# A change to a kernel

A Trainium2 kernel in Tile for eight cores. Each change is traced through the code before it is run; then its result is given, and at the end why.

## The inputs

From the reference program:

~~~python
kernel_name = 'mk_audio_tower_d1_tok_audfeat256_r4_b3420e'
~~~

The reference program's inputs, by name, type and shape, before any split over the cores:

~~~text
x: bfloat16 [64, 256, 128]
L0_tok_filt: bfloat16 [8, 128]
L0_tok_W_k: bfloat16 [1024, 64]
L0_tok_b_k: bfloat16 [64]
L0_attn_x_mix: bfloat16 [6, 64]
L0_attn_W_r: bfloat16 [64, 64]
L0_attn_W_k: bfloat16 [64, 64]
L0_attn_W_v: bfloat16 [64, 64]
L0_attn_W_o: bfloat16 [64, 64]
L0_attn_A_w: bfloat16 [64, 64]
L0_attn_B_w: bfloat16 [64, 64]
L0_attn_b_w: bfloat16 [64]
L0_attn_A_a: bfloat16 [64, 64]
L0_attn_B_a: bfloat16 [64, 64]
L0_attn_b_a: bfloat16 [64]
L0_attn_A_g: bfloat16 [64, 128]
L0_attn_B_g: bfloat16 [128, 64]
L0_attn_k_k: bfloat16 [64]
L0_attn_k_a: bfloat16 [64]
L0_attn_r_k: bfloat16 [64]
L0_attn_gn_w: bfloat16 [64]
L0_attn_gn_b: bfloat16 [64]
L0_ffn_gamma: bfloat16 [64]
L0_ffn_beta: bfloat16 [64]
L0_ffn_Wr: bfloat16 [64, 8]
L0_ffn_br: bfloat16 [8]
L0_ffn_W1: bfloat16 [8, 64, 128]
L0_ffn_b1: bfloat16 [8, 128]
L0_ffn_W2: bfloat16 [8, 128, 64]
L0_ffn_b2: bfloat16 [8, 64]
~~~

## The kernel

This version passes the check below. Parts that the changes do not touch are left out, as marked.

~~~python
import numpy as np
import ml_dtypes
import concourse.bass as bass
from concourse import mybir
F32 = mybir.dt.float32
F16 = mybir.dt.float16
BF16 = mybir.dt.bfloat16
I32 = mybir.dt.int32
U16 = mybir.dt.uint16
ACT = mybir.ActivationFunctionType
OP = mybir.AluOpType
DECAY_SCALE = -0.6065306597126334
KSH = 56.0 * float(np.log(2.0))
NLEV = 7
def _bc(ap, dim, n):
    shape = list(ap.shape)
    shape[dim] = n
    return ap.broadcast_to(shape)
def input_shard_spec():
    return {"x": (("core_a", "core_b", "hbm"), None, None)}
def _consts():
    i = np.arange(128)
    ident = np.eye(128)
    half = (i[:, None] // 64) == (i[None, :] // 64)
    cblk = np.eye(128) - half / 64.0
    tri = (i[:, None] <= i[None, :]) * 1.0
    avg2 = np.zeros((128, 2))
# ... lines 28 to 32 left out
    cdup = np.tile(c64, (2, 2))
    idup = np.tile(np.eye(64), (2, 2))
# ... lines 35 to 47 left out
def kernel(tc, ins, outs):
# ... lines 49 to 54 left out
    A = lambda n: ins["L0_attn_" + n]
    Fn = lambda n: ins["L0_ffn_" + n]
    x = ins["x"]
    SHARE = {"he0": ("big", 2), "he1": ("big", 2)}
    for a, b in (("og", "t1"), ("sqo", "sqk"), ("sqh", "sqk"), ("h2s", "asb"), ("yg", "tw"), ("repa", "rep"),
                 ("repo", "rep"), ("reph", "rep"), ("gt6", "gt"), ("gt7", "gt"), ("svb", "gt"), ("sq", "sqk"), ("repk", "sgt")):
        SHARE[a] = (b, 1)
    for j in range(8):
        SHARE[f"zs{j // 4}{j % 4}"] = ("zs", 3)
    for j, a in enumerate(("Vt", "ksb", "kf", "gsb")):
        SHARE[f"zq{j}"] = (a, 1)
    with tc.sbuf_pool(name="const", bufs=1) as cp, tc.sbuf_pool(name="work", bufs=1) as work, tc.psum_pool(
        name="ps0", bufs=3
    ) as pp0, tc.psum_pool(name="ps1", bufs=3) as pp1, tc.psum_pool(name="ps2", bufs=2) as pp2:
        pools = [pp0, pp1, pp2]
        def psq(q, shape, dt=F32):
            return pools[q].tile(shape, dt, name=f"ps{q}", tag=f"ps{q}")
        def ctile(shape, dt, name):
            return cp.tile(shape, dt, name=name)
        xtok = [ctile([128, 2, 4, 128], BF16, f"xtok{q}") for q in range(2)]
        def xload(q, eng):
            for hh in range(2):
                eng.dma_start(
                    out=xtok[q][:, hh], in_=x[4 * hh + 2 * q : 4 * hh + 2 * q + 2, :, :].flatten().rearrange("(p f) -> p f", p=128)
                )
        identb = ctile([128, 128], BF16, "identb")
        wk = ctile([128, 8, 64], BF16, "wk")
        filt = ctile([8, 128], BF16, "filt")
        cpk = ctile([128, pack.shape[1]], F16, "cpk")
        NBIG = 7
        ident, cblk, tri, ones128, blkc, cdup, idup = (cpk[:, 128 * k : 128 * k + 128] for k in range(NBIG))
        avg2f = cpk[:, 128 * NBIG : 128 * NBIG + 2]
        d8 = cpk[0:64, 128 * NBIG + 2 : 128 * NBIG + 10]
        wall = ctile([64, 8, 64], BF16, "wall")
        aat = ctile([64, 64], BF16, "aat")
        ba = ctile([64, 64], BF16, "ba")
        bsrc = ctile([64, 5, 64], BF16, "bsrc")
        mk = ctile([128, 512 + 64 * NLEV], U16, "mk")
        xload(0, nc.sync)
        nc.scalar.dma_start(out=identb[:], in_=c_id[:, :])
        nc.scalar.dma_start(out=wk[:], in_=ins["L0_tok_W_k"][:, :].rearrange("(f d) k -> d f k", f=8))
        nc.scalar.dma_start(out=filt[:], in_=ins["L0_tok_filt"][:, :])
        xload(1, nc.sync)
        nc.scalar.dma_start(out=cpk[:], in_=c_pack[:, :])
        nc.sync.dma_start(out=wall[:, 2], in_=A("W_k")[:, :])
        nc.sync.dma_start(out=wall[:, 1], in_=A("A_w")[:, :])
        nc.sync.dma_start(out=wall[:, 3], in_=A("W_v")[:, :])
        nc.sync.dma_start(out=aat[:], in_=A("A_a")[:, :])
        nc.sync.dma_start(out=ba[:], in_=A("B_a")[:, :])
        nc.sync.dma_start(out=wall[:, 0], in_=A("W_r")[:, :])
        nc.sync.dma_start(out=wall[:, 6:8], in_=A("A_g")[:, :].rearrange("k (g m) -> k g m", g=2))
        nc.sync.dma_start(out=bsrc[:, 0], in_=A("B_w")[:, :])
        nc.sync.dma_start(out=bsrc[:, 1:3], in_=A("B_g")[:, :].rearrange("(g k) m -> k g m", g=2))
        nc.sync.dma_start(out=bsrc[:, 3], in_=A("W_o")[:, :])
        nc.sync.dma_start(out=mk[:], in_=c_mask[:, :])
        NA = 9
        vrowa = ctile([NA, 128], BF16, "vrowa")
        vb = lambda ap: _bc(ap.unsqueeze(1), 1, 2)
        mix = A("x_mix")
        nc.gpsimd.dma_start(out=vrowa[0:4, :], in_=vb(mix[0:4, :]))
        nc.gpsimd.dma_start(out=vrowa[4:6, :], in_=vb(mix[3:5, :]))
        nc.gpsimd.dma_start(out=vrowa[6:8, :], in_=vb(_bc(mix[5:6, :], 0, 2)))
        nc.gpsimd.dma_start(out=vrowa[8:9, :], in_=vb(ins["L0_tok_b_k"][:].unsqueeze(0)))
        VN = [A("b_a"), A("k_k"), A("k_a"), A("r_k"), A("gn_w"), A("gn_b"), Fn("gamma"), Fn("beta")]
        NV = len(VN)
        vrow = ctile([NV, 128], BF16, "vrow")
        for k, v in enumerate(VN):
            nc.gpsimd.dma_start(out=vrow[k : k + 1, :], in_=vb(v[:].unsqueeze(0)))
        V_BA, V_KK, V_KA, V_RK, V_GW, V_GB, V_GAM, V_BET = range(NV)
        bwrow = ctile([128, 128], BF16, "bwrow")
        nc.gpsimd.dma_start(out=bwrow[:], in_=_bc(_bc(A("b_w")[:].unsqueeze(0).unsqueeze(1), 0, 128), 1, 2))
        w1 = ctile([128, 8, 128], BF16, "w1")
        w2 = ctile([128, 8, 64], BF16, "w2")
# ... lines 128 to 131 left out
        b2r = ctile([64, 64], BF16, "b2r")
        xT = [ctile([128, 2, 520], BF16, f"xT{q}") for q in range(2)]
        Asb = [work.tile([128, 4, 8, 128], F16, name=f"Asb{q}", tag=f"big_{q}", bufs=2) for q in range(2)]
        Esb = [[[ctile([128, 4, 128], F16, f"Esb{q}{hh}_{n}") for n in range(NLEV)] for hh in range(2)] for q in range(2)]
        XX = [[ctile([128, 1152], F16, f"XX{q}{hh}") for hh in range(2)] for q in range(2)]
        S0 = [ctile([128, 2, 128], BF16, f"S0{q}") for q in range(2)]
        E2 = [ctile([128, 4, 130], BF16, f"E2{q}") for q in range(2)]
        hs = [ctile([128, 2, 258], F16, f"hs{q}") for q in range(2)]
        hcp = [ctile([128, 512], F16, f"hcp{q}") for q in range(2)]
        xnb = [ctile([128, 512], F16, f"xn{q}") for q in range(2)]
        ygs_ = [ctile([128, 512], F16, f"ygs{q}") for q in range(2)]
        c2 = lambda t: t[:, 0:496].rearrange("p (a b) -> p a b", a=2)
        ysb = [[ctile([128, 4, 64], BF16, f"ysb{q}{hh}") for hh in range(2)] for q in range(2)]
        wbd = ctile([128, 2, 8, 128], F16, "wbd")
        bd = ctile([128, 5, 128], F16, "bd")
        kc = ctile([128, 2], F32, "kc")
        nc.vector.memset(xT[0][:, :, 512:520], 0.0)
        nc.vector.memset(xT[1][:, :, 512:520], 0.0)
        nc.vector.memset(kc[:, 0:1], KSH)
        nc.vector.memset(kc[:, 1:2], -KSH)
        for q in range(2):
            nc.vector.memset(hs[q][:, :, 0:1], 0.0)
        act0 = ctile([128, 1], F32, "act0")
        nc.scalar.activation(act0[:], kc[:, 0:1], ACT.Tanh)
        nc.vector.memset(wbd[:], 0.0)
        nc.vector.memset(bd[:], 0.0)
        id8 = work.tile([128, 512], F16, name="id8", tag="ygb_1", bufs=1)
        v8 = lambda t: t.rearrange("p (k i) -> p k i", i=128)
        def fill(q, hh):
            eng = nc.vector if q == 0 else nc.gpsimd
            if hh == 0 and q == 0:
                nc.vector.tensor_copy(v8(id8[:]), _bc(identb[:].unsqueeze(1), 1, 4))
            for w in range(2):
                eng.tensor_copy(XX[q][hh][:, 512 * w : 512 * w + 512], id8[:])
            if q == 1:
                for m in range(1, 4):
                    nc.gpsimd.memset(Asb[1][:, m, 4 * hh : 4 * hh + 4], 0.0)
            for n in range(NLEV):
                eng.tensor_copy(Esb[q][hh][n][:], v8(id8[:]))
        filtT = ctile([128, 8], BF16, "filtT")
        wc = ctile([128, 8, 64], F16, "wc")
        def xtrans(q):
            for hh in range(2):
                tp = psq(q, [128, 4, 128], BF16)
                for j in range(4):
                    nc.tensor.transpose(tp[:, j], xtok[q][:, hh, j], identb[:])
                dst = xT[q][:, hh, 0:512].rearrange("d (p j) -> d j p", j=4)
                if hh == 0:
                    nc.vector.tensor_copy(dst, tp[:])
                else:
                    nc.scalar.copy(dst, tp[:])
        fps = psq(1, [128, 8], BF16)
        nc.tensor.transpose(fps[:], filt[:], identb[0:8, 0:8])
        nc.vector.tensor_copy(filtT[:], fps[:])
        nc.vector.tensor_tensor(out=wc[:], in0=wk[:], in1=_bc(filtT[:].unsqueeze(2), 2, 64), op=OP.mult)
        xtrans(0)
        avg2 = ctile([128, 2], BF16, "avg2")
        vec8 = ctile([128, NA], F32, "vec8")
        h_ = [work.tile([128, 512], F16, name=f"h_{q}", tag=f"h_{q}", bufs=1) for q in range(2)]
        def conv(q):
            hp = psq(q, [128, 512])
            for hh in range(2):
                for f in range(8):
                    nc.tensor.matmul(
                        hp[64 * hh : 64 * hh + 64], lhsT=wc[:, f], rhs=xT[q][:, hh, f : f + 512],
                        start=(f == 0), stop=(f == 7),
                    )
            if q == 0:
                vps8 = psq(2, [128, NA], BF16)
                nc.tensor.transpose(vps8[:], vrowa[:], identb[0:NA, 0:NA])
                nc.vector.tensor_copy(vec8[:], vps8[:])
            nc.scalar.activation(h_[q][:], hp[:], ACT.Relu, bias=vec8[:, 8:9])
            nc.gpsimd.tensor_copy(c2(hcp[q]), h_[q][:].rearrange("p (a b) -> p a b", a=2)[:, :, 0:248])
        conv(0)
        aps = psq(2, [64, 64], BF16)
        nc.tensor.transpose(aps[:], aat[:], identb[0:64, 0:64])
        aaT = ctile([64, 64], BF16, "aaT")
        nc.scalar.copy(aaT[:], aps[:])
        abps = psq(2, [64, 64])
        nc.tensor.matmul(abps[:], lhsT=aaT[:], rhs=ba[:], start=True, stop=True)
        vcab = ctile([64, 2, 64], F16, "vcab")
        nc.scalar.copy(vcab[:, 1], abps[:])
        nc.vector.tensor_copy(avg2[:], avg2f)
        rm = ctile([64, 2], F32, "rm")
        nc.vector.reduce_sum(rm[:, 0:1], wall[:, 3], axis=mybir.AxisListType.X)
        nc.vector.tensor_scalar(rm[:, 0:1], rm[:, 0:1], -1.0 / 64, None, OP.mult)
        nc.vector.tensor_scalar(vcab[:, 0], wall[:, 3], rm[:, 0:1], None, OP.add)
        wm = ctile([64, 2, 8, 64], F16, "wm")
        for lo, hi, src in ((0, 4, wall[:, 0:4]), (4, 6, vcab[:]), (6, 8, wall[:, 6:8])):
            nc.vector.tensor_tensor(
                out=wm[:, 1, lo:hi], in0=src, in1=_bc(vec8[0:64, lo:hi].unsqueeze(2), 2, 64), op=OP.mult
            )
            nc.vector.tensor_sub(wm[:, 0, lo:hi], src, wm[:, 1, lo:hi])
        vec = ctile([128, NV], F32, "vec")
        nkk = ctile([128, 4], F32, "nkk")
        col = lambda k: vec[:, k : k + 1]
        bsf = ctile([64, 5, 64], F16, "bsf")
        rkbd = ctile([128, 128], F16, "rkbd")
        ident32 = ctile([128, 128], F32, "ident32")
        def prep1():
            for d in range(2):
                wps = psq(2, [128, 8, 64])
                nc.tensor.matmul(
                    wps[:].rearrange("p a b -> p (a b)"), lhsT=cdup[0:64], rhs=wm[:, d].rearrange("p a b -> p (a b)"),
                    start=True, stop=True,
                )
                nc.vector.tensor_copy(wbd[0:64, d, :, 0:64], wps[0:64])
                nc.scalar.copy(wbd[64:128, d, :, 64:128], wps[64:128])
        def prep2():
            vps = psq(2, [128, NV], BF16)
            nc.tensor.transpose(vps[:], vrow[:], identb[0:NV, 0:NV])
            nc.vector.tensor_copy(vec[:], vps[:])
            nc.vector.tensor_scalar(nkk[:, 0:1], col(V_KK), -1.0, None, OP.mult)
            nc.vector.tensor_scalar(nkk[:, 1:2], col(V_KA), -0.5, 1.0, OP.mult, OP.add)
            nc.vector.tensor_scalar(nkk[:, 2:3], col(V_KA), 0.5, None, OP.mult)
            nc.vector.tensor_scalar(nkk[:, 3:4], col(V_BA), 0.5, None, OP.mult)
            nc.vector.reduce_sum(rm[:, 1:2], bsrc[:, 3], axis=mybir.AxisListType.X)
            nc.vector.tensor_scalar(rm[:, 1:2], rm[:, 1:2], -1.0 / 64, None, OP.mult)
            nc.vector.tensor_copy(bsf[:, 0:4], bsrc[:, 0:4])
            nc.vector.tensor_scalar(bsf[:, 4], bsrc[:, 3], rm[:, 1:2], None, OP.add)
            bps_ = psq(2, [128, 5, 64])
            nc.tensor.matmul(
                bps_[:].rearrange("p a b -> p (a b)"), lhsT=idup[0:64], rhs=bsf[:].rearrange("p a b -> p (a b)"),
                start=True, stop=True,
            )
            nc.vector.tensor_copy(bd[0:64, :, 0:64], bps_[0:64])
            nc.scalar.copy(bd[64:128, :, 64:128], bps_[64:128])
            nc.vector.tensor_copy(ident32[:], ident)
            nc.gpsimd.tensor_scalar(rkbd[:], blkc, col(V_RK), 0.0, OP.mult, OP.add)
        for q in range(2):
            nc.gpsimd.memset(Asb[q][:, 0], 0.0)
            nc.gpsimd.memset(S0[q][:], 0.0)
            nc.gpsimd.memset(E2[q][:, :, 0:1], 2.0**56)
        for m in range(1, 4):
            nc.gpsimd.memset(Asb[0][:, m], 0.0)
        for hh in range(2):
            sl = slice(64 * hh, 64 * hh + 64)
            nc.gpsimd.dma_start(out=w1[sl], in_=Fn("W1")[:, :, :].rearrange("e d h -> d e h"))
            nc.gpsimd.dma_start(out=wr[sl], in_=Fn("Wr")[:, :])
            nc.gpsimd.memset(w1bd[64 - 64 * hh : 128 - 64 * hh, hh], 0.0)
        nc.gpsimd.dma_start(out=w2[:], in_=Fn("W2")[:, :, :].rearrange("e h d -> h e d"))
        nc.gpsimd.dma_start(out=b1r[:], in_=Fn("b1")[:, :])
        nc.gpsimd.dma_start(out=brb[:], in_=_bc(Fn("br")[:].unsqueeze(0), 0, 128))
        nc.gpsimd.dma_start(out=b2r[:], in_=_bc(Fn("b2")[:, :].unsqueeze(0), 0, 8))
        for q in range(2):
            for t in (hcp[q], xnb[q], ygs_[q]):
                nc.gpsimd.memset(t[:, 496:512], 0.0)
        ffn = []
        def ffn_prep():
            for hh in range(2):
                sl = slice(64 * hh, 64 * hh + 64)
                nc.gpsimd.tensor_scalar(w1bd[sl, hh], w1[sl], vec[sl, V_GAM : V_GAM + 1], 0.0, OP.mult, OP.add)
            betb = ctile([128, 1], BF16, "betb")
            nc.vector.tensor_copy(betb[:], col(V_BET))
            bps = psq(2, [128, 8])
            for e in range(8):
                nc.tensor.matmul(bps[:, e : e + 1], lhsT=w1[0:64, e], rhs=betb[0:64], start=True, stop=True)
            b1ps = psq(2, [128, 8], BF16)
            nc.tensor.transpose(b1ps[:], b1r[:], identb[0:8, 0:8])
            b1s = ctile([128, 8], F32, "b1s")
            nc.vector.tensor_copy(b1s[:], b1ps[:])
            b1c = ctile([128, 8], F32, "b1c")
            nc.vector.tensor_tensor(out=b1c[:], in0=bps[:], in1=b1s[:], op=OP.add)
            betf = ctile([64, 128], BF16, "betf")
            nc.vector.tensor_copy(betf[:], _bc(betb[0:64], 1, 128))
            rps = psq(2, [128, 8])
            nc.tensor.matmul(rps[:], lhsT=betf[:], rhs=wr[0:64], start=True, stop=True)
            brc = ctile([128, 8], F32, "brc")
            nc.vector.tensor_tensor(out=brc[:], in0=rps[:], in1=brb[:], op=OP.add)
            wrbd = ctile([128, 2, 8], F16, "wrbd")
            nc.gpsimd.memset(wrbd[:], 0.0)
            for hh in range(2):
                sl = slice(64 * hh, 64 * hh + 64)
                nc.gpsimd.tensor_scalar(wrbd[sl, hh], wr[sl], vec[sl, V_GAM : V_GAM + 1], 0.0, OP.mult, OP.add)
            b2p = ctile([64, 8, 64], F16, "b2p")
            nc.gpsimd.tensor_tensor(
                out=b2p[:], in0=_bc(b2r[:].unsqueeze(1), 1, 8), in1=_bc(d8.unsqueeze(2), 2, 64), op=OP.mult
            )
            ffn.append((b1c, brc, wrbd, b2p))
        def stream(q):
            def ps(shape, dt=F32):
                return psq(q, shape, dt)
            def wt(shape, dt, name):
                tag, n = SHARE.get(name, (name, 1))
                return work.tile(shape, dt, name=f"{name}_{q}", tag=f"{tag}_{q}", bufs=n)
            def rsqrt_bc(sq, scale, eps, op, nm, wide=False):
                st = ps([128, 4, 2])
                for c in range(4):
                    nc.tensor.matmul(st[:, c], lhsT=sq[:, 128 * c : 128 * c + 128], rhs=avg2[:], start=True, stop=True)
                xx = wt([128, 8], F32, "nx" + nm)
                yy = wt([128, 8], F32, "ny" + nm)
                tt = wt([128, 8], F32, "nt" + nm)
                uu = wt([128, 8], F32, "nu" + nm)
                nc.vector.tensor_scalar(xx[:], st[:].rearrange("p a b -> p (a b)"), scale, eps, OP.mult, op)
                nc.vector.tensor_scalar(yy[:].bitcast(I32), xx[:].bitcast(I32), -0.5, 1597463007.0, OP.mult, OP.add)
                nc.vector.tensor_mul(tt[:], yy[:], yy[:])
                nc.vector.tensor_mul(tt[:], tt[:], xx[:])
                nc.vector.tensor_scalar(uu[:], tt[:], 0.375, -1.25, OP.mult, OP.add)
                nc.vector.tensor_mul(uu[:], uu[:], tt[:])
                rep = wt([128, 4, 2, 64], F32 if wide else F16, "rep" + nm)
                bb = lambda t: _bc(t[:].unsqueeze(2), 2, 64)
                nc.vector.scalar_tensor_tensor(
                    rep[:].rearrange("p a b c -> p (a b) c"), bb(uu), 1.875, bb(yy), OP.add, OP.mult
                )
                bc = ps([128, 512])
                for c in range(4):
                    nc.tensor.matmul(
                        bc[:, 128 * c : 128 * c + 128], lhsT=rep[:, c].rearrange("p a b -> p (a b)"),
                        rhs=ident32[:] if wide else ident, start=True, stop=True,
                    )
                return bc
            if q == 1:
                xtrans(1)
                conv(1)
            h = h_[q]
            hc = ps([128, 512])
            nc.tensor.matmul(hc[:], lhsT=cblk, rhs=h[:], start=True, stop=True)
            sq = wt([128, 512], BF16, "sq")
            nc.scalar.activation(sq[:], hc[:], ACT.Square)
            yield
            bc = rsqrt_bc(sq, 1.0, 1e-5, OP.add, "a")
            nc.vector.tensor_tensor(
                out=hs[q][:, :, 1:257], in0=h[:].rearrange("p (a b) -> p a b", a=2),
                in1=bc[:].rearrange("p (a b) -> p a b", a=2), op=OP.mult,
            )
            yield
            def proj(k, pq=q):
                pr = psq(pq, [128, 2, 256])
                nc.tensor.matmul(pr[:], lhsT=wbd[:, 0, k], rhs=hs[q][:, :, 1:257], start=True, stop=False)
                nc.tensor.matmul(pr[:], lhsT=wbd[:, 1, k], rhs=hs[q][:, :, 0:256], start=False, stop=True)
                return pr[:].rearrange("p a b -> p (a b)")
            pw = proj(1)
            tw = wt([128, 512], F16, "tw")
            nc.scalar.activation(tw[:], pw, ACT.Tanh)
            pk = proj(2)
            ksb = wt([128, 512], F16, "ksb")
            nc.scalar.copy(ksb[:], pk)
            sqk = wt([128, 512], BF16, "sqk")
            nc.scalar.activation(sqk[:], pk, ACT.Square, scale=col(V_KK))
            p2 = ps([128, 4, 128])
            for c in range(4):
                nc.tensor.matmul(p2[:, c], lhsT=tw[:, 128 * c : 128 * c + 128], rhs=bd[:, 0], start=True, stop=False)
                nc.tensor.matmul(p2[:, c], lhsT=ones128, rhs=bwrow[:], start=False, stop=True)
            sgt = wt([128, 4, 128], F32, "sgt")
            nc.scalar.activation(sgt[:], p2[:], ACT.Tanh, scale=0.5)
            sg = wt([128, 4, 128], F16, "sg")
            nc.vector.tensor_scalar(sg[:], sgt[:], 0.5, 0.5, OP.mult, OP.add)
            cum = ps([128, 4, 128])
            for c in range(4):
                nc.tensor.matmul(cum[:, c], lhsT=sg[:, c], rhs=tri, start=True, stop=True)
            E3 = wt([128, 512], BF16, "E3")
            nc.scalar.activation(E2[q][:, :, 1:129], cum[:], ACT.Exp, bias=kc[:, 0:1], scale=DECAY_SCALE)
            nc.scalar.activation(
                E3[:], cum[:].rearrange("p a b -> p (a b)"), ACT.Exp, bias=kc[:, 1:2], scale=-DECAY_SCALE
            )
            yield
            pa = proj(5)
            ath = wt([128, 512], F16, "ath")
            nc.scalar.activation(ath[:], pa, ACT.Tanh, bias=nkk[:, 3:4], scale=0.5)
            bck = rsqrt_bc(sqk, 64.0, 1e-24, OP.max, "k", wide=True)
            kkn = wt([128, 512], F16, "kkn")
            nc.vector.scalar_tensor_tensor(kkn[:], ksb[:], nkk[:, 0:1], bck[:], OP.mult, OP.mult)
            asb = wt([128, 512], F16, "asb")
            nc.vector.tensor_scalar(asb[:], ath[:], -0.5, -0.5, OP.mult, OP.add)
            t1 = wt([128, 512], F16, "t1")
            nc.vector.tensor_scalar(t1[:], ath[:], nkk[:, 2:3], nkk[:, 1:2], OP.mult, OP.add)
            aab = wt([128, 512], F16, "aab")
            nc.vector.tensor_mul(aab[:], kkn[:], asb[:])
# ... lines 400 to 403 left out
            ar = wt([128, 4, 2, 128], BF16, "ar")
            v4 = lambda t: t.rearrange("p (a b) -> p a b", a=4)
            nc.vector.tensor_mul(bt[:], aab[:], E3[:])
            nc.vector.tensor_mul(ar[:, :, 0], v4(kkn[:]), E2[q][:, :, 0:128])
            nc.vector.tensor_mul(kt[:], kf[:], E3[:])
            pr = proj(0)
            nc.vector.tensor_mul(ar[:, :, 1], v4(pr), E2[q][:, :, 1:129])
            def pairs(m, hh, pq):
                sl = slice(64 * hh, 64 * hh + 64)
                am = psq(pq, [128, 4, 128])
                src = bt if m < 2 else kt
                for c in range(2):
                    for p in range(2):
                        cg = 2 * p + c
                        nc.tensor.matmul(
                            am[:, 2 * c + p], lhsT=src[sl, 128 * cg : 128 * cg + 128], rhs=ar[sl, cg, m % 2],
                            start=True, stop=True,
                        )
                msk = _bc(mk[:, 128 * m : 128 * m + 128].unsqueeze(1), 1, 4)
                nc.vector.copy_predicated(Asb[q][:, m, 4 * hh : 4 * hh + 4], msk, am[:])
            pairs(0, 0, q)
            pairs(0, 1, q)
            rk = wt([128, 512], F16, "rk")
            nc.vector.tensor_mul(rk[:], pr, kf[:])
            yield
            side = sidework(q, proj, (rk, bt, kt), pairs)
            aux = {}
            def level(n, hh):
                s = 1 << n
                X = XX[q][hh]
                hv = lambda t, two: t.rearrange("p (a two s) -> p a two s", two=2, s=s)[:, :, two]
                pe = ps([128, 256])
                xh = hv(X[:, 0:512], 0)
                ns = 64 // s
# ... lines 438 to 442 left out
                E = Esb[q][hh][n][:].rearrange("p k i -> p (k i)")
                msk = _bc(mk[:, 512 + 64 * n : 576 + 64 * n].unsqueeze(1), 1, 4)
                eh = hv(E, 0)
                e4 = Esb[q][hh][n][:].rearrange("p k (a two s) -> p k a two s", two=2, s=s)[:, :, :, 0]
# ... lines 447 to 449 left out
                last = n == NLEV - 1
                pxt = ps([128, 2, 256])
                xth = hv(X[:, 512:1024], 1)
                if not last:
# ... lines 454 to 463 left out
                if last:
                    nc.scalar.copy(xth, pxt[:, 1].rearrange("p (a s) -> p a s", s=s))
                else:
                    w = X[:, 0 : 2 * (512 + s)].rearrange("p (w z) -> p w z", w=2)[:, :, 0:512]
                    w = w.rearrange("p w (a two s) -> p w a two s", two=2, s=s)[:, :, :, 0]
                    nc.scalar.copy(w, pxt[:].rearrange("p w (a s) -> p w a s", s=s))
            for n in range(NLEV):
                for hh in range(2):
                    level(n, hh)
                for _ in range(2):
                    aux.update(next(side, {}))
                yield
            for d in side:
                aux.update(d)
# ... lines 478 to 550 left out
            xnf, hcf, ygf = xnb[q][:], hcp[q][:], ygs_[q][:]
            def tok(ap, j):
                return ap.rearrange("k (t j) -> k t j", j=4)[:, :, j]
            NT = 128
            heb = {}
            ypb = {}
            def z1(hh, es):
                if hh not in heb:
                    heb[hh] = wt([128, 8, 512], BF16, f"he{hh}")
                sl = slice(64 * hh, 64 * hh + 64)
                for e in es:
                    zp = ps([128, 512])
                    nc.tensor.matmul(zp[:], lhsT=w1bd[:, hh, e], rhs=xnf, start=True, stop=True)
                    nc.scalar.activation(heb[hh][:, e], zp[:], ACT.Gelu, bias=b1c[:, e : e + 1])
# ... lines 565 to 600 left out
            nc.vector.tensor_copy(wT[:], wtp[:])
            def z2(hh, j):
                sl = slice(64 * hh, 64 * hh + 64)
                if j == 0:
# ... lines 605 to 641 left out
            zq = [psq((0, 0, 0, 2)[j], [NT, 8, 64]) for j in range(4)]
            def zexp(e):
                for j in range(4):
                    nc.tensor.matmul(
                        zq[j][:, e], lhsT=tok(heb[1][:, e], j), rhs=w2[:, e], start=True, stop=True
                    )
            yq = ps([NT, 4, 64])
            sl = slice(64, 128)
            nc.tensor.matmul(
                yq[:].rearrange("p a b -> p (a b)"), lhsT=wT[:],
                rhs=b2p[:, 4:8].rearrange("p a b -> p (a b)"), start=True, stop=True,
            )
            ym = lambda j, lhsT, rhs: nc.tensor.matmul(
                yq[:, j], lhsT=lhsT, rhs=rhs, start=False, stop=True, skip_group_check=True
            )
            for e in range(4):
                zexp(e)
            zsq = [wt([NT, 8, 64], F16, f"zq{j}") for j in range(4)]
            def zmul(j, lo, hi):
                nc.vector.tensor_tensor(
                    out=zsq[j][:, lo:hi], in0=zq[j][:, lo:hi], in1=_bc(wf[:, 4 + j, lo:hi].unsqueeze(2), 2, 64),
                    op=OP.mult,
                )
            for e in range(4, 8):
                z1(1, (e,))
                j = e - 4
                ym(j, tok(hcf, j), ident[:, sl])
                ym(j, tok(ygf, j), bd[:, 3, sl])
                yield
            for j in range(4):
                zmul(j, 0, 4)
            for e in range(4, 8):
                zexp(e)
            for j in range(4):
                for e in range(4):
                    ym(j, ident[0:NT, 0:NT], zsq[j][:, e])
            for j in range(4):
                zmul(j, 4, 8)
                for e in range(4, 8):
                    ym(j, ident[0:NT, 0:NT], zsq[j][:, e])
            nc.vector.tensor_copy(ysb[q][1][0:NT], yq[:])
            yield
        def sidework(q, proj_, rk, pairs):
            def ps(shape, dt=F32):
                return psq(2, shape, dt)
            def wt(shape, dt, name):
                tag, n = SHARE.get(name, (name, 1))
                return work.tile(shape, dt, name=f"{name}_{q}", tag=f"{tag}_{q}", bufs=n)
            def proj(k):
                return proj_(k, 2)
            bt, kt = rk[1], rk[2]
            pvt = ps([128, 4, 128])
            for c in range(4):
                p, cc = divmod(c, 2)
                o = 128 * cc
                nc.tensor.matmul(pvt[:, c], lhsT=hs[q][:, p, 1 + o : 129 + o], rhs=wbd[:, 0, 4], start=True, stop=False)
                nc.tensor.matmul(pvt[:, c], lhsT=hs[q][:, p, o : 128 + o], rhs=wbd[:, 1, 4], start=False, stop=True)
            Vt = wt([128, 4, 128], F16, "Vt")
            nc.scalar.copy(Vt[:], pvt[:])
            yield {"Vt": Vt}
            pairs(2, 0, 2)
            yield {}
            pairs(2, 1, 2)
            yield {}
            tb = ps([128, 4, 128], BF16)
            for p in range(2):
                o = 256 * p
                nc.tensor.transpose(tb[:, 2 * p], bt[:, o : o + 128], identb[:])
                nc.tensor.transpose(tb[:, 2 * p + 1], kt[:, o : o + 128], identb[:])
            bk = wt([128, 4, 128], BF16, "bk")
            nc.scalar.copy(bk[:], tb[:])
            yield {"bk": bk}
            rp = ps([128, 4, 64])
            for p in range(2):
                for hh in range(2):
# ... lines 717 to 720 left out
            rsb = wt([128, 4, 64], F16, "rsb0")
            nc.scalar.copy(rsb[:], rp[:])
            yield {"rsb0": rsb}
            pairs(1, 0, 2)
            yield {}
            pairs(1, 1, 2)
            yield {}
            pairs(3, 0, 2)
            yield {}
            pairs(3, 1, 2)
            yield {}
            gl = []
            for k in (6, 7):
                pg = proj(k)
                gt = wt([128, 512], F16, f"gt{k}")
                nc.scalar.activation(gt[:], pg, ACT.Tanh, scale=0.5)
                gs = wt([128, 512], F16, f"gs{k}")
                nc.gpsimd.tensor_scalar(gs[:], gt[:], 0.5, 0.5, OP.mult, OP.add)
                gl.append(gs)
                yield {}
            gp = ps([128, 512])
            nc.tensor.matmul(gp[:], lhsT=bd[:, 1], rhs=gl[0][:], start=True, stop=False)
            nc.tensor.matmul(gp[:], lhsT=bd[:, 2], rhs=gl[1][:], start=False, stop=True)
            gsb = wt([128, 512], F16, "gsb")
            nc.scalar.copy(gsb[:], gp[:])
            ggw = wt([128, 512], F16, "ggw")
            nc.gpsimd.tensor_scalar(ggw[:], gsb[:], col(V_GW), 0.0, OP.mult, OP.add)
            yield {"ggw": ggw}
            pv = proj(3)
            vsb = wt([128, 512], F16, "vsb")
            nc.scalar.copy(vsb[:], pv)
            yield {}
            sps = ps([128, 512])
            nc.tensor.matmul(sps[:], lhsT=rkbd[:], rhs=rk[0][:], start=True, stop=True)
            sv = wt([128, 512], F16, "sv")
            nc.vector.tensor_mul(sv[:], sps[:], vsb[:])
            svb = wt([128, 512], F16, "svb")
            nc.gpsimd.tensor_scalar(svb[:], sv[:], 1.0, col(V_GB), OP.mult, OP.add)
            ygb = wt([128, 512], F16, "ygb")
            nc.gpsimd.tensor_mul(ygb[:], svb[:], gsb[:])
            yield {"ygb": ygb}
        live = [stream(0), stream(1)]
        def run(q, n):
            for _ in range(n):
                if next(live[q], None) is not None:
                    pass
        run(0, 1)
        prep1()
        run(0, 1)
        run(1, 1)
        prep2()
        run(0,1)
        fill(0, 0)
        fill(0, 1)
        run(1,1)
        run(0, 2)
        ffn_prep()
        run(1, 2)
        fill(1, 0)
        fill(1, 1)
        run(0, 3)
        run(1, 2)
        run(0, 4)
        run(1, 4)
        run(0, 4)
        run(1, 7)
        run(0, 100)
        run(1, 100)
        every = [[ctile([128, 8, 256], BF16, f"every{q}{hh}") for hh in range(2)] for q in range(2)]
        ov = out[:, :, :].rearrange("(r g s) t c -> g r (s t c)", r=8, g=4).rearrange("g r (p f) -> g p r f", p=124)
        order = [(0, 0), (0, 1), (1, 0), (1, 1)]
        with tc.collective(
            replica_groups=[list(range(8))], shared_outs=[every[q][hh][:] for q, hh in order], sems=4
        ) as cc:
            for k, (q, hh) in enumerate(order):
                cc.remote_dma_broadcast_einops(
                    every[q][hh][:], ysb[q][hh][:].rearrange("p j c -> p (j c)"), remote_sem=cc.sems[k],
                    repeat="R p f -> S p R f",
                )
            for k, (q, hh) in enumerate(order):
                cc.wait_inc(cc.sems[k], 16, acquire=[every[q][hh][:]])
        for k, (q, hh) in enumerate(order):
# ... lines 803 to 805 left out
~~~

## The check

Each version is built for the chip and then run in the instruction-level simulator with its race detector on. The run must end, and the outputs must be finite and agree with the reference within bounds. A version can fail by a data race, a semaphore race, a deadlock, NaN or inf, wrong values, a read of memory that it has not written, or a refusal by the build. The simulator fills memory that was never written with NaN and refuses most reads of bytes that still belong to an earlier tile. Tile gives a tile its slot at its first write; tiles of one tag take their slots in the order in which the code first writes them, while other ready work may be reordered; a deadlock over slots is found when the kernel is built.

## Change 1, to the kernel above

~~~diff
--- before.py
+++ after.py
@@ -180,64 +180,137 @@
                     nc.vector.tensor_copy(dst, tp[:])
                 else:
                     nc.scalar.copy(dst, tp[:])
-        fps = psq(1, [128, 8], BF16)
-        nc.tensor.transpose(fps[:], filt[:], identb[0:8, 0:8])
-        nc.vector.tensor_copy(filtT[:], fps[:])
-        nc.vector.tensor_tensor(out=wc[:], in0=wk[:], in1=_bc(filtT[:].unsqueeze(2), 2, 64), op=OP.mult)
-        xtrans(0)
+        def wtq(q, shape, dt, name):
+            tag, n = SHARE.get(name, (name, 1))
+            return work.tile(shape, dt, name=f"{name}_{q}", tag=f"{tag}_{q}", bufs=n)
+        reps = {}
+        def rs_stats(q, sq, nm):
+            st = psq(q, [128, 4, 2])
+            for c in range(4):
+                nc.tensor.matmul(st[:, c], lhsT=sq[:, 128 * c : 128 * c + 128], rhs=avg2[:], start=True, stop=True)
+            return st
+        def rs_steps(q, st, scale, eps, op, nm, wide=False):
+            xx = wtq(q, [128, 8], F32, "nx" + nm)
+            yy = wtq(q, [128, 8], F32, "ny" + nm)
+            tt = wtq(q, [128, 8], F32, "nt" + nm)
+            uu = wtq(q, [128, 8], F32, "nu" + nm)
+            rep = wtq(q, [128, 4, 2, 64], F32 if wide else F16, "rep" + nm)
+            reps[q, nm] = rep
+            bb = lambda t: _bc(t[:].unsqueeze(2), 2, 64)
+            V = nc.vector
+            return [
+                lambda: V.tensor_scalar(xx[:], st[:].rearrange("p a b -> p (a b)"), scale, eps, OP.mult, op),
+                lambda: V.tensor_scalar(yy[:].bitcast(I32), xx[:].bitcast(I32), -0.5, 1597463007.0, OP.mult, OP.add),
+                lambda: V.tensor_mul(tt[:], yy[:], yy[:]),
+                lambda: V.tensor_mul(tt[:], tt[:], xx[:]),
+                lambda: V.tensor_scalar(uu[:], tt[:], 0.375, -1.25, OP.mult, OP.add),
+                lambda: V.tensor_mul(uu[:], uu[:], tt[:]),
+                lambda: V.scalar_tensor_tensor(
+                    rep[:].rearrange("p a b c -> p (a b) c"), bb(uu), 1.875, bb(yy), OP.add, OP.mult
+                ),
+            ]
+        def rs_bcast(q, nm, wide=False):
+            rep = reps[q, nm]
+            bc = psq(q, [128, 512])
+            for c in range(4):
+                nc.tensor.matmul(
+                    bc[:, 128 * c : 128 * c + 128], lhsT=rep[:, c].rearrange("p a b -> p (a b)"),
+                    rhs=ident32[:] if wide else ident, start=True, stop=True,
+                )
+            return bc
         avg2 = ctile([128, 2], BF16, "avg2")
         vec8 = ctile([128, NA], F32, "vec8")
         h_ = [work.tile([128, 512], F16, name=f"h_{q}", tag=f"h_{q}", bufs=1) for q in range(2)]
-        def conv(q):
-            hp = psq(q, [128, 512])
-            for hh in range(2):
-                for f in range(8):
-                    nc.tensor.matmul(
-                        hp[64 * hh : 64 * hh + 64], lhsT=wc[:, f], rhs=xT[q][:, hh, f : f + 512],
-                        start=(f == 0), stop=(f == 7),
-                    )
-            if q == 0:
-                vps8 = psq(2, [128, NA], BF16)
-                nc.tensor.transpose(vps8[:], vrowa[:], identb[0:NA, 0:NA])
-                nc.vector.tensor_copy(vec8[:], vps8[:])
-            nc.scalar.activation(h_[q][:], hp[:], ACT.Relu, bias=vec8[:, 8:9])
-            nc.gpsimd.tensor_copy(c2(hcp[q]), h_[q][:].rearrange("p (a b) -> p a b", a=2)[:, :, 0:248])
-        conv(0)
-        aps = psq(2, [64, 64], BF16)
-        nc.tensor.transpose(aps[:], aat[:], identb[0:64, 0:64])
         aaT = ctile([64, 64], BF16, "aaT")
-        nc.scalar.copy(aaT[:], aps[:])
-        abps = psq(2, [64, 64])
-        nc.tensor.matmul(abps[:], lhsT=aaT[:], rhs=ba[:], start=True, stop=True)
         vcab = ctile([64, 2, 64], F16, "vcab")
-        nc.scalar.copy(vcab[:, 1], abps[:])
-        nc.vector.tensor_copy(avg2[:], avg2f)
         rm = ctile([64, 2], F32, "rm")
-        nc.vector.reduce_sum(rm[:, 0:1], wall[:, 3], axis=mybir.AxisListType.X)
-        nc.vector.tensor_scalar(rm[:, 0:1], rm[:, 0:1], -1.0 / 64, None, OP.mult)
-        nc.vector.tensor_scalar(vcab[:, 0], wall[:, 3], rm[:, 0:1], None, OP.add)
         wm = ctile([64, 2, 8, 64], F16, "wm")
-        for lo, hi, src in ((0, 4, wall[:, 0:4]), (4, 6, vcab[:]), (6, 8, wall[:, 6:8])):
-            nc.vector.tensor_tensor(
-                out=wm[:, 1, lo:hi], in0=src, in1=_bc(vec8[0:64, lo:hi].unsqueeze(2), 2, 64), op=OP.mult
-            )
-            nc.vector.tensor_sub(wm[:, 0, lo:hi], src, wm[:, 1, lo:hi])
         vec = ctile([128, NV], F32, "vec")
         nkk = ctile([128, 4], F32, "nkk")
         col = lambda k: vec[:, k : k + 1]
         bsf = ctile([64, 5, 64], F16, "bsf")
         rkbd = ctile([128, 128], F16, "rkbd")
         ident32 = ctile([128, 128], F32, "ident32")
-        def prep1():
-            for d in range(2):
-                wps = psq(2, [128, 8, 64])
+        def conv_mm(q, hp, lo, hi):
+            for k in range(lo, hi):
+                hh, f = divmod(k, 8)
                 nc.tensor.matmul(
-                    wps[:].rearrange("p a b -> p (a b)"), lhsT=cdup[0:64], rhs=wm[:, d].rearrange("p a b -> p (a b)"),
-                    start=True, stop=True,
+                    hp[64 * hh : 64 * hh + 64], lhsT=wc[:, f], rhs=xT[q][:, hh, f : f + 512],
+                    start=(f == 0), stop=(f == 7),
                 )
-                nc.vector.tensor_copy(wbd[0:64, d, :, 0:64], wps[0:64])
-                nc.scalar.copy(wbd[64:128, d, :, 64:128], wps[64:128])
-        def prep2():
+        def relu(q, hp):
+            nc.scalar.activation(h_[q][:], hp[:], ACT.Relu, bias=vec8[:, 8:9])
+            nc.gpsimd.tensor_copy(c2(hcp[q]), h_[q][:].rearrange("p (a b) -> p a b", a=2)[:, :, 0:248])
+        def center(q):
+            hc = psq(q, [128, 512])
+            nc.tensor.matmul(hc[:], lhsT=cblk, rhs=h_[q][:], start=True, stop=True)
+            sq = wtq(q, [128, 512], BF16, "sq")
+            nc.scalar.activation(sq[:], hc[:], ACT.Square)
+            return sq
+        def hsmul(q, bc):
+            nc.vector.tensor_tensor(
+                out=hs[q][:, :, 1:257], in0=h_[q][:].rearrange("p (a b) -> p a b", a=2),
+                in1=bc[:].rearrange("p (a b) -> p a b", a=2), op=OP.mult,
+            )
+        def wmul(lo, hi, src):
+            nc.vector.tensor_tensor(
+                out=wm[:, 1, lo:hi], in0=src, in1=_bc(vec8[0:64, lo:hi].unsqueeze(2), 2, 64), op=OP.mult
+            )
+            nc.vector.tensor_sub(wm[:, 0, lo:hi], src, wm[:, 1, lo:hi])
+        def wprod(d):
+            wps = psq(2, [128, 8, 64])
+            nc.tensor.matmul(
+                wps[:].rearrange("p a b -> p (a b)"), lhsT=cdup[0:64], rhs=wm[:, d].rearrange("p a b -> p (a b)"),
+                start=True, stop=True,
+            )
+            return wps
+        def wstore(d, wps):
+            nc.vector.tensor_copy(wbd[0:64, d, :, 0:64], wps[0:64])
+            nc.scalar.copy(wbd[64:128, d, :, 64:128], wps[64:128])
+        ET = mybir.EngineType
+        with tc.manual_schedule(engines={ET.PE, ET.Activation, ET.DVE}):
+            xtrans(0)
+            fps = psq(1, [128, 8], BF16)
+            nc.tensor.transpose(fps[:], filt[:], identb[0:8, 0:8])
+            nc.vector.tensor_copy(filtT[:], fps[:])
+            xtrans(1)
+            nc.vector.tensor_tensor(out=wc[:], in0=wk[:], in1=_bc(filtT[:].unsqueeze(2), 2, 64), op=OP.mult)
+            hp0 = psq(0, [128, 512])
+            conv_mm(0, hp0, 0, 16)
+            vps8 = psq(2, [128, NA], BF16)
+            nc.tensor.transpose(vps8[:], vrowa[:], identb[0:NA, 0:NA])
+            nc.vector.tensor_copy(vec8[:], vps8[:])
+            relu(0, hp0)
+            aps = psq(2, [64, 64], BF16)
+            nc.tensor.transpose(aps[:], aat[:], identb[0:64, 0:64])
+            nc.scalar.copy(aaT[:], aps[:])
+            nc.vector.tensor_copy(avg2[:], avg2f)
+            nc.vector.reduce_sum(rm[:, 0:1], wall[:, 3], axis=mybir.AxisListType.X)
+            nc.vector.tensor_scalar(rm[:, 0:1], rm[:, 0:1], -1.0 / 64, None, OP.mult)
+            nc.vector.tensor_scalar(vcab[:, 0], wall[:, 3], rm[:, 0:1], None, OP.add)
+            wmul(0, 4, wall[:, 0:4])
+            hp1 = psq(1, [128, 512])
+            conv_mm(1, hp1, 0, 3)
+            sq0 = center(0)
+            abps = psq(2, [64, 64])
+            nc.tensor.matmul(abps[:], lhsT=aaT[:], rhs=ba[:], start=True, stop=True)
+            nc.scalar.copy(vcab[:, 1], abps[:])
+            conv_mm(1, hp1, 3, 7)
+            st0 = rs_stats(0, sq0, "a")
+            stp = rs_steps(0, st0, 1.0, 1e-5, OP.add, "a")
+            wmul(6, 8, wall[:, 6:8])
+            wmul(4, 6, vcab[:])
+            for f in stp:
+                f()
+            w0 = wprod(0)
+            w1_ = wprod(1)
+            conv_mm(1, hp1, 7, 11)
+            bc0 = rs_bcast(0, "a")
+            wstore(0, w0)
+            hsmul(0, bc0)
+            wstore(1, w1_)
+            conv_mm(1, hp1, 11, 16)
+            relu(1, hp1)
             vps = psq(2, [128, NV], BF16)
             nc.tensor.transpose(vps[:], vrow[:], identb[0:NV, 0:NV])
             nc.vector.tensor_copy(vec[:], vps[:])
@@ -257,7 +330,13 @@
             nc.vector.tensor_copy(bd[0:64, :, 0:64], bps_[0:64])
             nc.scalar.copy(bd[64:128, :, 64:128], bps_[64:128])
             nc.vector.tensor_copy(ident32[:], ident)
-            nc.gpsimd.tensor_scalar(rkbd[:], blkc, col(V_RK), 0.0, OP.mult, OP.add)
+        nc.gpsimd.tensor_scalar(rkbd[:], blkc, col(V_RK), 0.0, OP.mult, OP.add)
+        def ln1(q):
+            sq = center(q)
+            st = rs_stats(q, sq, "a")
+            for f in rs_steps(q, st, 1.0, 1e-5, OP.add, "a"):
+                f()
+            hsmul(q, rs_bcast(q, "a"))
         for q in range(2):
             nc.gpsimd.memset(Asb[q][:, 0], 0.0)
             nc.gpsimd.memset(S0[q][:], 0.0)
@@ -315,46 +394,11 @@
                 tag, n = SHARE.get(name, (name, 1))
                 return work.tile(shape, dt, name=f"{name}_{q}", tag=f"{tag}_{q}", bufs=n)
             def rsqrt_bc(sq, scale, eps, op, nm, wide=False):
-                st = ps([128, 4, 2])
-                for c in range(4):
-                    nc.tensor.matmul(st[:, c], lhsT=sq[:, 128 * c : 128 * c + 128], rhs=avg2[:], start=True, stop=True)
-                xx = wt([128, 8], F32, "nx" + nm)
-                yy = wt([128, 8], F32, "ny" + nm)
-                tt = wt([128, 8], F32, "nt" + nm)
-                uu = wt([128, 8], F32, "nu" + nm)
-                nc.vector.tensor_scalar(xx[:], st[:].rearrange("p a b -> p (a b)"), scale, eps, OP.mult, op)
-                nc.vector.tensor_scalar(yy[:].bitcast(I32), xx[:].bitcast(I32), -0.5, 1597463007.0, OP.mult, OP.add)
-                nc.vector.tensor_mul(tt[:], yy[:], yy[:])
-                nc.vector.tensor_mul(tt[:], tt[:], xx[:])
-                nc.vector.tensor_scalar(uu[:], tt[:], 0.375, -1.25, OP.mult, OP.add)
-                nc.vector.tensor_mul(uu[:], uu[:], tt[:])
-                rep = wt([128, 4, 2, 64], F32 if wide else F16, "rep" + nm)
-                bb = lambda t: _bc(t[:].unsqueeze(2), 2, 64)
-                nc.vector.scalar_tensor_tensor(
-                    rep[:].rearrange("p a b c -> p (a b) c"), bb(uu), 1.875, bb(yy), OP.add, OP.mult
-                )
-                bc = ps([128, 512])
-                for c in range(4):
-                    nc.tensor.matmul(
-                        bc[:, 128 * c : 128 * c + 128], lhsT=rep[:, c].rearrange("p a b -> p (a b)"),
-                        rhs=ident32[:] if wide else ident, start=True, stop=True,
-                    )
-                return bc
-            if q == 1:
-                xtrans(1)
-                conv(1)
+                f = rs_stats(q, sq, nm)
+                for step in rs_steps(q, f, scale, eps, op, nm, wide):
+                    step()
+                return rs_bcast(q, nm, wide)
             h = h_[q]
-            hc = ps([128, 512])
-            nc.tensor.matmul(hc[:], lhsT=cblk, rhs=h[:], start=True, stop=True)
-            sq = wt([128, 512], BF16, "sq")
-            nc.scalar.activation(sq[:], hc[:], ACT.Square)
-            yield
-            bc = rsqrt_bc(sq, 1.0, 1e-5, OP.add, "a")
-            nc.vector.tensor_tensor(
-                out=hs[q][:, :, 1:257], in0=h[:].rearrange("p (a b) -> p a b", a=2),
-                in1=bc[:].rearrange("p (a b) -> p a b", a=2), op=OP.mult,
-            )
-            yield
             def proj(k, pq=q):
                 pr = psq(pq, [128, 2, 256])
                 nc.tensor.matmul(pr[:], lhsT=wbd[:, 0, k], rhs=hs[q][:, :, 1:257], start=True, stop=False)
@@ -764,12 +808,8 @@
             for _ in range(n):
                 if next(live[q], None) is not None:
                     pass
-        run(0, 1)
-        prep1()
-        run(0, 1)
-        run(1, 1)
-        prep2()
         run(0,1)
+        ln1(1)
         fill(0, 0)
         fill(0, 1)
         run(1,1)
~~~

### Trace

1. The diff, hunk by hunk.
 - Hunk 1a: the inline `fps`, `wc`, `xtrans(0)`, `conv`, `prep1` go. New helpers appear: `wtq`, `rs_stats`, `rs_steps`, `rs_bcast`, `conv_mm`, `relu`, `center`, `hsmul`, `wmul`, `wprod`, `wstore`.
 - Hunk 1b: a `tc.manual_schedule` block over PE, Activation and DVE emits both `xtrans`, both convolutions, the first normalisation of stream 0, the `wbd` build and the body of `prep2`. Tags: ps0, ps1 (3 slots each), ps2 (2 slots), plus sqk_0, rep_0 and nxa_0 to nua_0.
 - Hunk 2: the gpsimd write of `rkbd` moves out of the block, and `ln1(q)` is added.
 - Hunk 3: `rsqrt_bc` is rebuilt from helpers. `stream` loses its convolution, its centering, its `hs` product and two `yield` lines.
 - Hunk 4: the driver loses `run(0, 1)`, `prep1()`, `run(0, 1)`, `run(1, 1)`, `prep2()` and gains `ln1(1)` after `run(0,1)`.

2. PSUM slots in the manual block.
 - ps0 takes tp, tp, hp0, hc, st0, bc0. hc needs the first tp free, which the DVE copy does. st0 needs the second tp, freed by `nc.scalar.copy(dst, tp[:])`. bc0 needs hp0, freed by `relu(0, hp0)`. Each release precedes its need in engine order.
 - ps1 takes fps, tp, tp, hp1. hp1 needs fps, freed by the `filtT` copy.
 - ps2 takes vps8, aps, abps, w0, w1_, vps, bps_. abps needs the `vec8` copy; w0 needs the `aaT` copy; w1_ needs the `vcab[:, 1]` copy; vps needs both halves of `wstore(0, w0)`; bps_ needs `wstore(1, w1_)`. All are emitted earlier. No cycle over slots appears.

3. Is there a cycle across the three fixed engine orders?
 - ACT runs the two xT copies, relu 0, `aaT`, Square, `vcab`, wstore 0, wstore 1, relu 1, the bd copy.
 - PE reaches abps after hc; hc needs relu 0, which needs `vec8` from DVE, and that copy follows only `wc` and the vps8 transpose.
 - DVE's `wmul(4, 6, vcab[:])` waits on the ACT copy, which waits on abps. PE's `wprod(0)` comes after st0 and waits on wm.
 - bc0 waits on the seven DVE steps, none of which waits on anything after `rs_stats`. hsmul waits on bc0, which PE issues before its next DVE wait. No engine waits on something queued behind itself.

4. Does splitting `conv_mm` at 3, 7 and 11 harm the accumulation? `start=(f == 0)` fires at k = 0 for partitions 0–63 and at k = 8 for 64–127. The matmuls between go to ps0 and ps2 tiles, which are other banks. The Trainium skill's PSUM page says the clear covers the bank and the quadrants written, so the k = 8 start leaves the first half's bits alone. The split closes.

5. Writers before readers in the block: `wbd` and `bd` memsets, the `xT` tail memsets and `hs[q][:, :, 0:1]` are all emitted above it. `vec`, `nkk`, `bsf` and `ident32` are written inside it. `rkbd` is written after `vec`. `w1_` does not overwrite the name `w1`. `rs_steps` binds `st` as an argument, so the lambdas hold the right tile. These names close.

6. The driver. Count the `yield` lines in `stream`.
 - Before: #1 after `sq`, #2 after `hs`, #3 after `E3`, #4 after `rk`, #5 after level 0.
 - After: #1 after `E3`, #2 after `rk`, #3 after level 0, since the first two are deleted. Lines 400 to 403 are left out; four lines must hold at least the creation of `kf`, `bt` and `kt` and the write of `kf`, leaving no place for a `yield`.

7. Stream 0.
 - Before: three runs reach `E3`, then `fill(0, 0)`, `fill(0, 1)`, then `run(0, 2)` gives `rk` and level 0.
 - After: `run(0,1)` reaches `E3`, the fills come, `run(0, 2)` gives `rk` and level 0. Two yields and two runs were removed together, so the fills still precede level 0.

8. Stream 1.
 - Before: `run(1, 1)` gives `sq`; `run(1,1)` after the fills of stream 0 gives `hs`; `run(1, 2)` gives `E3` and `rk`; then `fill(1, 0)`, `fill(1, 1)`.
 - After: two yields were removed but only one `run(1, 1)`. The kept `run(1,1)` now reaches `E3`, and the unchanged `run(1, 2)` gives `rk` and then level 0. Only afterwards come `fill(1, 0)` and `fill(1, 1)`. Stream 1 is one stage ahead of its fill.

9. Who else writes what level 0 of stream 1 touches? `XX[1][hh]` gets its identity from `eng.tensor_copy(XX[q][hh][:, 512 * w : 512 * w + 512], id8[:])`, only in `fill`. `Esb[1][hh][0]` gets its base from `eng.tensor_copy(Esb[q][hh][n][:], v8(id8[:]))`, also only in `fill`. No other printed initial writer exists. Level 0 builds `xh = hv(X[:, 0:512], 0)` as an operand for `pe`, the views `eh` and `e4` on `Esb`, and `msk` on `mk`. The lines consuming them (438 to 442, 447 to 449, 454 to 463) are left out, but `xh` is named for the product into `pe`, and X's first printed write inside `level` is the `nc.scalar.copy` at its end.

10. Could the scheduler repair it by moving the fill up? Dependencies follow the order in which the code traces accesses: the fill comes after level 0's accesses, so it is ordered behind them as a later write. It cannot supply level 0's input.

11. Further harm in the same stage. After levels (0,0) and (0,1), `next(side, {})` runs twice: first Vt, then `pairs(2, 0, 2)`, which does `copy_predicated` into `Asb[1][:, 2, 0:4]`. Zeros for m = 1 to 3 of Asb[1] come only from `nc.gpsimd.memset(Asb[1][:, m, 4 * hh : 4 * hh + 4], 0.0)` in `fill`, which now runs later and erases the product. The fill likewise resets XX and Esb to the identity, undoing level 0. So values would be wrong too, had the read gone by.

12. Weighing. The manual block closes on slots, engine order, accumulation and names. The driver shift is fixed by the code text and holds on every schedule: level 0 of stream 1 uses XX[1] and Esb[1] before their first fill. That comes before any output comparison, so the forecast is a read of never-written memory. NaN spreading from that read and wrong values from the late fill are weaker alternatives.

Verdict before the run: it reads memory that it has not written, or goes out of bounds (chance of passing: 3 in 100).

### Result

The version read memory that it had not written, or went out of bounds.

~~~text
concourse.bass_interp.WorkerFailure: Worker process crashed during simulation: 1 (exit code 1), 2 (exit code 1), 3 (exit code 1), 4 (exit code 1), 5 (exit code 1), 6 (exit code 1), 7 (exit code 1), 8 (exit code 1)
Worker 1 raised RuntimeError: Attempt to read data for sbuf tensor XX10_196 (id: 61) accessed memory that's uninitialized
(The other workers' errors are in this exception's `raised`, and on stderr.)
~~~

## Trying a fix

Steps 8 and 9 found this fault: `XX10_196` is `XX[1][0]`, read by level 0 of stream 1 before `fill(1, 0)`. Deleting the kept `run(1,1)` removes the second surplus advance; `run(1, 2)` then stops at `rk`, which also cures `Esb[1]` and `Asb[1]`.

~~~diff
--- before.py
+++ after.py
@@ -813,5 +813,4 @@
         fill(0, 0)
         fill(0, 1)
-        run(1,1)
         run(0, 2)
         ffn_prep()
~~~

Stream 1 now reaches `E3` and `rk` in `run(1, 2)`, and both fills precede level 0, as in the passing kernel. All later stages regain their old alignment, with `hs[1]` already written by `ln1(1)`. The emission order on the PSUM tags returns to the known one from there. The remaining risk is a fault in the manual block or in numerics that the crash hid; the trace closed the block's slots, engine order and accumulation. Chance of passing: 90 in 100.

The patched version passed the check.

The run confirms that the fills of stream 1 now precede its level 0 and that nothing the crash hid fails this check; the patched version was not run on a chip. It cures the fault by restoring the order: level 0 of stream 1 again comes after its fill and waits for it, as in the kernel before the change. The manual block stays; only the early start of stream 1's `E3` stage, ahead of `run(0, 2)`, is given up. Keeping `run(1,1)` and cutting the next `run(1, 2)` to one step would also fit the count.

## Why change 1 failed

The deciding rule, that the simulator refuses a read such as this one of SBUF bytes nothing has written, comes from the message. The order comes from the code: before the change, the count of driver runs stopped stream 1 at `rk` until `fill(1, 0)` and `fill(1, 1)` had been traced.

A chip (not run) would compute level 0 from leftover SBUF contents, and the late fill would then reset `XX[1]`, `Esb[1]` and three planes of `Asb[1]`. The result would very likely be wrong; the lines that read `Asb[1]` back are left out.

The trace in hindsight. The forecast was right, and by the real cause. Steps 6 to 8 decided it. One word of step 3 is too strong: the `vec8` copy does not follow "only" `wc` and the transpose, since DVE also queues the `filtT` copy and one `xT` copy of each stream ahead of it. Those wait only on earlier work, so the finding of no cycle stands. Step 9 rested on left-out lines of `level` for the consuming read, and step 6 on the omitted lines 400 to 403. The message confirms that bytes of the tile are read which nothing has written, though not by which line, and it fits the count that assumes no `yield` in the latter. The later erasure named in step 11 is absent from the patched version, because there the fill of stream 1 precedes `pairs(2, 0, 2)`. The pass also shows no fault that this check catches in the manual block of steps 2 to 5, which the patch leaves as it was.

To carry over. When a change removes `yield` lines from a generator that a driver advances by counts, recount for each stream which stage every remaining call reaches, and check that each buffer's first fill is still traced before the stage that reads it.
